# A change to a kernel

A Trainium2 kernel in raw Bass. Each change is traced through the code before it is run; then its result is given, and at the end why.

## The inputs

From the reference program:

~~~python
kernel_name = 'mk_gnn_resnorm_d4_gnn_r16_0a25a1'
~~~

The reference program's inputs, by name, type and shape:

~~~text
x: float32 [3125, 256]
src: int32 [53125]
dst: int32 [53125]
edge_type_3: int32 [53125]
edge_type_8: int32 [53125]
edge_weight: float32 [53125]
node_type_4: int32 [3125]
L0_gnn_W: float32 [256, 256]
L0_gnn_M: float32 [256, 256]
L1_gnn_W0: float32 [256, 256]
L1_gnn_al0: float32 [4, 64]
L1_gnn_ar0: float32 [4, 64]
L1_gnn_b0: float32 [256]
L1_gnn_W1: float32 [256, 256]
L1_gnn_al1: float32 [4, 64]
L1_gnn_ar1: float32 [4, 64]
L1_gnn_b1: float32 [256]
L2_gnn_W_Q: float32 [3, 4, 8, 32, 32]
L2_gnn_W_K: float32 [3, 4, 8, 32, 32]
L2_gnn_W_V: float32 [3, 4, 8, 32, 32]
L2_gnn_W_E: float32 [3, 3, 8, 32, 32]
L2_gnn_mu: float32 [3, 8, 3]
L2_gnn_Wo: float32 [3, 256, 256]
L2_gnn_bo: float32 [3, 256]
L2_gnn_ln1_g: float32 [3, 256]
L2_gnn_ln1_b: float32 [3, 256]
L2_gnn_ln2_g: float32 [3, 256]
L2_gnn_ln2_b: float32 [3, 256]
L2_gnn_w1: float32 [3, 256, 1024]
L2_gnn_b1: float32 [3, 1024]
L2_gnn_w2: float32 [3, 1024, 256]
L2_gnn_b2: float32 [3, 256]
L2_gnn_out_g: float32 [256]
L2_gnn_out_b: float32 [256]
L3_gnn_weight: float32 [8, 8192]
~~~

## The kernel

This version passes the check below. Parts that the changes do not touch are left out, as marked.

~~~python
from collections import namedtuple
from contextlib import ExitStack, contextmanager
import numpy as np
import concourse.bass as bass
from concourse import mybir
F32 = mybir.dt.float32
BF16 = mybir.dt.bfloat16
I32 = mybir.dt.int32
ALU = mybir.AluOpType
ACT = mybir.ActivationFunctionType
AX = mybir.AxisListType
P = 128
# ... lines 13 to 18 left out
HD = 8
EP, EJ = 128, 416
RG, RP = 4, 104
SORT_J = 16
# ... lines 23 to 28 left out
BODY = 8
# ... lines 30 to 32 left out
WC = P // HD
NW = CH // WC
NWS = -(-CHS // WC)
REC = 8
F_SRC, F_I3, F_I8, F_W, F_LO, F_DST = range(6)
LG = 4
# ... lines 39 to 49 left out
class Link:
    def __init__(self, eng, sem, idle=None):
        self.idle = idle
        self.eng, self.sem, self.base, self.n, self.i, self.per = eng, sem, 0, 0, None, 0
    def do(self, ins):
        ins.then_inc(self.sem, 1)
        self.n += 1
        return self.n
    def wait(self, at=None):
        v = self.base + (self.n if at is None else at)
        self.eng.wait_ge(self.sem, v if self.i is None else self.i * self.per + v)
# ... lines 61 to 74 left out
def build(nc, io):
# ... lines 76 to 97 left out
    ident = keep("ident", [P, P])
# ... lines 99 to 108 left out
    def stage():
        with nc.cleanup_on_exit():
            with ExitStack() as st:
                class S:
# ... lines 113 to 116 left out
                    def sem(self, name):
                        return nc.alloc_semaphore(nc.make_name(name, True))
# ... lines 119 to 131 left out
    with stage() as s:
        s_c, s_z, s_i = s.sem("c"), s.sem("z"), s.sem("i")
        io_i = s.sb("io_i", [P, P], I32)
        io_p = s.sb("io_p", [P, 1], I32)
        with nc.Block() as blk:
            @blk.gpsimd
            def _(e):
                nc.gpsimd.iota(io_i[:, :], pattern=[[1, P]], base=0, channel_multiplier=0).then_inc(s_i, 1)
                nc.gpsimd.iota(io_p[:, :], pattern=[[0, 1]], base=0, channel_multiplier=1).then_inc(s_i, 1)
                nc.gpsimd.memset(ident[:, :], 0.0).then_inc(s_z, 1)
# ... lines 142 to 153 left out
    with ExitStack() as sorting:
        def skeep(name, shape, dt=F32):
            return sorting.enter_context(nc.sbuf_tensor(name, shape, dt))
        R = skeep("R", [EP, EJ, REC])
        hi_c = skeep("hi_c", [EP, EJ])
        oh_hi = skeep("oh_hi", [EP, EJ, T], BF16)
        with stage() as s:
# ... lines 161 to 166 left out
            s_in, s_p, s_r, s_v, s_t, s_pad, s_fill, s_d, s_si = (s.sem(n) for n in ("in", "p", "r", "v", "t", "pad", "fill", "d", "si"))
            most, whole = (RG - 1) * RP * EP, (EJ - 1) * EP
            with nc.Block() as blk:
# ... lines 170 to 207 left out
                def _(e):
# ... lines 209 to 229 left out
                    for f in range(7):
                        e.wait_ge(s_t, f + 1)
                        o = hi_c[:, :] if f == 6 else R[:, :, f]
# ... lines 233 to 237 left out
                def _(e):
                    e.wait_ge(s_r, 1)
                    for f in range(7):
                        for g in range(RG):
                            last = nc.tensor.transpose(ptr[f][:, g * RP:(g + 1) * RP],
                                                       rows[:, f, g * EP:(g + 1) * EP], ident[0:RP, 0:RP])
                        last.then_inc(s_t, 1)
        pref = skeep("pref", [P, T, EJ + 1])
        with stage() as s:
            oh = s.sb("oh", [EP, 2, SORT_J, P], BF16)
            pc = [s.ps(f"pc{k}", [P, 512]) for k in range(2)]
            s_o, s_m, s_e = (s.sem(n) for n in ("o", "m", "e"))
            with nc.Block() as blk:
                @blk.vector
                def _(e):
                    e.sem_inc(s_m, 2)
                    def step(u, par, i):
                        e.wait_ge(s_m, u + 1)
                        nc.vector.tensor_tensor(oh[:, par, :, :], bc(iota_row[0:EP, :], 1, SORT_J),
                                                bc(R[:, bass.ds(u * SORT_J, SORT_J), F_LO], 2, P), ALU.is_equal
# ... lines 258 to 260 left out
                def _(e):
                    def step(u, par, i):
                        e.wait_ge(s_o, u + 1)
                        e.wait_ge(s_e, u + 1)
                        for k in range(SORT_J):
                            last = nc.tensor.matmul(pc[par][:, k * T:(k + 1) * T], oh[:, par, k, :],
                                                    oh_hi[:, bass.ds(u * SORT_J + k, 1), :].rearrange("p a t -> p (a t)"),
                                                    start=True, stop=True)
                        last.then_inc(s_m, 1)
                    steps(e, NSORT, step)
                @blk.scalar
                def _(e):
                    e.sem_inc(s_e, 2)
                    def step(u, par, i):
                        e.wait_ge(s_m, u + 3)
                        nc.scalar.copy(pref[:, :, bass.ds(u * SORT_J + 1, SORT_J)],
                                       pc[par][:, 0:SORT_J * T].rearrange("p (j t) -> p t j", t=T)).then_inc(s_e, 1)
                    steps(e, NSORT, step)
        with stage() as s:
# ... lines 280 to 289 left out
            below = s.sb("below", [P, 2 * LG, T])
# ... lines 291 to 301 left out
            s_vp, s_up, s_tp, s_mp, s_pr, s_qt, s_qm = (s.sem(n) for n in ("vp", "up", "tp", "mp", "pr", "qt", "qm"))
            s_qp, s_qn, s_ts, s_kt = (s.sem(n) for n in ("qp", "qn", "ts", "kt"))
            drow = s.sb("drow", [EP, 2, SORT_J, EP], I32)
            ab = s.sb("ab", [EP, SORT_J, P], BF16)
            oh = s.sb("oh", [EP, SORT_J, P], BF16)
# ... lines 307 to 323 left out
            px = s.ps("px", [P, 512])
            py = s.ps("py", [P, 512])
# ... lines 326 to 328 left out
            s_tri, s_o, s_t, s_a, s_l, s_v, s_f, s_r, s_go, s_out = (
                s.sem(n) for n in ("tri", "o", "t", "a", "l", "v", "f", "r", "go", "out"))
            s_w, s_xt, s_xe, s_py, s_pw, s_ey, s_ew, s_ti, s_tz, s_tr, s_tt, s_ab = (
                s.sem(n) for n in ("w", "xt", "xe", "py", "pw", "ey", "ew", "ti", "tz", "tr", "tt", "ab"))
            s_d = [s.sem("d0"), s.sem("d1")]
            s_yo = [s.sem("yo0"), s.sem("yo1")]
            with nc.Block() as blk:
# ... lines 336 to 367 left out
                def _(e):
# ... lines 369 to 379 left out
                    def turn(u):
# ... lines 381 to 383 left out
                        for k in range(SORT_J):
                            last = nc.tensor.transpose(pt[k // 8][:, k % 8, 0:EP], oh[:, k, :], ident_b[0:EP, 0:EP])
                        last.then_inc(s_t, 1)
                    def rows(u):
                        if u:
                            e.wait_ge(s_xe, u)
                        for h in range(2):
                            last = nc.tensor.transpose(px[:, h * P:(h + 1) * P], X[:, u, h * P:(h + 1) * P], ident[:, :])
                        last.then_inc(s_xt, 1)
                    def tables_of(u):
# ... lines 394 to 399 left out
                        if u == 2:
                            e.wait_ge(s_ts, 1)
                            e.wait_ge(s_tr, 1)
                            nc.tensor.transpose(pty[:, 0:T], ty_r[:, :], ident[0:T, 0:T]).then_inc(s_tt, 1)
# ... lines 404 to 408 left out
                    nc.tensor.matmul(pty[:, T:2 * T], ones[:, :], tot[:, :], start=True, stop=True).then_inc(s_mp, 1)
# ... lines 410 to 429 left out
                def _(e):
# ... lines 431 to 437 left out
                    def match(u):
                        for k in range(SORT_J):
                            last = nc.scalar.activation(ab[:, k, :], iota_row[0:EP, :], ACT.Abs, scale=-1.0,
                                                        bias=R[:, u * SORT_J + k, F_LO:F_LO + 1])
# ... lines 442 to 445 left out
                        nc.scalar.activation(oh[:, :, :], ab[:, :, :], ACT.Relu, scale=-1.0, bias=1.0).then_inc(s_o, 1)
# ... lines 447 to 453 left out
                    def columns(u):
                        e.wait_ge(s_xt, u + 1)
                        nc.scalar.copy(xT[:, u % 2, :], px[:, 0:D]).then_inc(s_xe, 1)
# ... lines 457 to 471 left out
                def _(e):
# ... lines 473 to 478 left out
                    e.wait_ge(s_mp, 1)
# ... lines 480 to 491 left out
                    for u in range(NSORT):
                        j0 = u * SORT_J
                        last = u == NSORT - 1
                        L.step(nc.vector.tensor_copy(dcol[:, :], R[:, j0:j0 + SORT_J, F_DST]))
                        if u == 0:
                            e.wait_ge(s_up, 4)
                            B.do(nc.vector.tensor_tensor(own[:, 0, :], send[0:T, 1:T + 1], ident[0:T, 0:T], ALU.mult))
# ... lines 499 to 502 left out
                        if u == 2:
# ... lines 504 to 508 left out
                            B.do(nc.vector.scalar_tensor_tensor(odd[:, :], pairs[:, :], 2.0, chunks[:, :], ALU.mult, ALU.subtract))
                            B.step(nc.vector.tensor_tensor_scan(pend[:, :], zero[:, :], pairs[:, :], 0.0, ALU.add, ALU.add))
                            B.step(nc.vector.tensor_tensor(own[:, 1, :], pend[0:T, :], ident[0:T, 0:T], ALU.mult))
# ... lines 512 to 521 left out
                        if u == 5:
                            for g in range(LG):
                                B.do(nc.vector.scalar_tensor_tensor(below[:, g, :], pend[:, :], at[:, 1, g:g + 1], odd[:, :],
                                                                    ALU.is_le, ALU.mult, accum_out=less[:, 0, g:g + 1]))
                                B.do(nc.vector.scalar_tensor_tensor(below[:, LG + g, :], pend[:, :], at[:, 2, g:g + 1], odd[:, :],
                                                                    ALU.is_equal, ALU.mult, accum_out=less[:, 1, g:g + 1]))
                            B.wait()
                            B.step(nc.vector.scalar_tensor_tensor(less[:, 1, :], less[:, 1, :], float(CH), less[:, 0, :],
                                                                  ALU.mult, ALU.subtract))
# ... lines 531 to 556 left out
                def _(e):
# ... lines 558 to 571 left out
                    for u in range(NSORT):
                        e.wait_ge(s_r, u + 1)
                        e.sem_inc(s_go, 1)
                        for j in range(u * SORT_J, (u + 1) * SORT_J):
                            nc.gpsimd.indirect_dma_start(
                                out=rec, out_offset=bass.IndirectOffsetOnAxis(ap=slot[:, j:j + 1], axis=0),
                                in_=R[:, j, :], in_offset=None).then_inc(s_out, 16)
# ... lines 579 to 584 left out
    neg_i = keep("neg_i", [P, P])
    def tables(es, pair):
        nw, n, steps_ = (NW, CH, PAIRS) if pair else (NWS, CHS, CHS)
        own = lambda name, shape, dt=F32: es.enter_context(nc.sbuf_tensor(nc.make_name(name, True), shape, dt))
        return Lay(nw, pair, own("tile_", [1, steps_], I32), own("lo_", [P, n]), lo_row_p if pair else lo_row_s,
                   own("pen", [P, nw, P + 1], BF16), own("link", [P, nw, 2 * LH], BF16))
    def tiles_at(engine, table, i, n):
        _, vals = nc.values_load_multi_w_load_instructions(
            table[0:1, bass.ds(i, n)], engines=[engine], min_val=0, max_val=T - 1,
            skip_runtime_bounds_check_because="they come from a minimum with T - 1")
        return vals
    def order(text):
# ... lines 597 to 604 stand in the diff
        order_v = ORDER_V_DOTS if dots else ORDER_V_SUMS
        order_t = ORDER_T_DOTS if dots else ORDER_T_SUMS
        RW, LOB = 4, 3
        NQ, UC = WC // 4, 2 if lay.pair else 1
        NU, NB = WC // UC, 3 if dots else 5
        QU, HU = NU // NQ, NU // 2
        NEAR = WC - 4
        NP, NS = (2 * NQ, NU) if dots else (2, NQ)
# ... lines 613 to 616 left out
        with stage() as s:
# ... lines 618 to 631 left out
            oh = scratch[:, 0:2 * WC * P].rearrange("p (b c n) -> p b c n", b=2, c=WC)
# ... lines 633 to 635 left out
            FR, S1 = tail[:, 0:2 * P], tail[:, 2 * P:3 * P]
            F, R = FR[:, 0:P], FR[:, P:2 * P]
            oht = s.sb("oht", [P, LOB, NHALF], BF16)
            scw = s.sb("scw", [P, 2, HD, WC])
            inF, inR, outF, outR = (s.sb(n, [P, 2, LH]) for n in ("inF", "inR", "outF", "outR"))
            colF, colR = (s.sb(n, [P, 32]) for n in ("colF", "colR"))
            dg = s.sb("dg", [P, 2])
            G = s.sb("G", [P, HD // 2, 2])
            gr = s.sb("gr", [1, HD])
            facs = s.sb("facs", [P, 2, HD])
            if plus is not None:
                bb = s.sb("bb", [P, D])
                s_bb = s.sem("bb")
            pq = [s.ps(f"pq{k}", [P, 512]) for k in range(3 if dots else 1)]
# ... lines 650 to 662 stand in the diff
                @blk.sync
                def _(e):
                    if plus is not None:
                        e.dma_start(bb[:, :], plus[1].unsqueeze(0).to_broadcast([P, D])).then_inc(s_bb, 16)
                    for k in range(2 * nw - (NQ - quads(nw - 1)) // 2):
                        if k >= LOB:
                            e.wait_ge(s_q, NP // 2 * (k - LOB + 1))
                        e.dma_start(oht[:, k % LOB, :], lo_row[:, k * NHALF:(k + 1) * NHALF].to_broadcast([P, NHALF])
                                    ).then_inc(s_lo[k % LOB], 16)
                @blk.gpsimd
                def _(e):
                    for w in range(nw):
                        for q in range(quads(w)):
                            if dots and w >= RW - 1:
                                e.wait_ge(s_pp, (w + 3 - RW) * NU + QU * (q + 1))
                            elif w >= RW:
                                e.wait_ge(s_pp, (w + 2 - RW) * NS + q + 1)
                            if dots and w:
                                e.wait_ge(s_mul, 3 + (w - 1) * NP + 2 * q + 2)
                            if w >= (1 if dots else RW):
                                e.sem_inc(s_go, 1)
# ... lines 684 to 689 left out
                def _(e):
                    e.sem_inc(s_pp, 2 * NS)
                    def tiles(w):
                        return tiles_at(mybir.EngineType.PE, lay.tile, w * NU, QU * quads(w))
                    def qhalf(w, tl, p):
                        k = w * NP + p
                        e.wait_ge(s_ev, 2 * w + p // 4 + 1)
                        e.wait_ge(s_mul, k + 1)
# ... lines 698 to 703 left out
                        last.then_inc(s_q, 1)
                    def qrows(w, tl, q):
# ... lines 706 to 709 left out
                        e.wait_ge(s_ev, 2 * w + q // 2 + 1)
                        if q == 0:
                            e.wait_ge(s_red, w + 2)
                        for c in range(4 * q, 4 * q + 4):
                            lhs = oht[:, (2 * w + q // 2) % LOB, (c % 8) * P:(c % 8 + 1) * P]
                            last = nc.tensor.matmul(pq[0][:, c * 3 * HD:(c + 1) * 3 * HD], lhs,
                                                    Qs[:, bass.ds(tl[c], 1), :, :].rearrange("p a r d -> p (a r d)"),
                                                    start=True, stop=True)
                        if q % 2:
                            last.then_inc(s_q, 1)
                    def T1(w):
                        if w:
# ... lines 722 to 731 stand in the diff
                                         start=True, stop=True).then_inc(s_Gm, 1)
                    def T5(w):
                        e.wait_ge(s_eg, w + 1)
                        last = nc.tensor.transpose(ex_t, S1, ident[:, :])
# ... lines 736 to 741 stand in the diff
                        nc.tensor.matmul(fac, first_row, neg_r[:, :], start=False, stop=False)
                        nc.tensor.matmul(fac, first_row, gr[:, :], start=False, stop=True).then_inc(s_fac, 1)
                    def agg(w, n):
                        if n % HU == 0:
                            e.wait_ge(s_oh, 2 * w + n // HU + 1)
                        if n == 0:
                            e.wait_ge(s_ex, w + 1)
                        if dots and n == NU - 1:
                            e.wait_ge(s_mp, w + 1)
                        elif n % QU == 0:
                            e.wait_ge(s_m, w * NQ + n // QU + 1)
                        e.wait_ge(s_acc, w * NU + n + 1)
                        for c in range(UC):
                            last = nc.tensor.matmul(pp[(w * NU + n) % NB][:, 0:W8], oh[:, w % 2, UC * n + c, :], one(w, UC * n + c, 0, W8),
                                                    start=(c == 0), stop=(c == UC - 1))
                        if n % US == US - 1:
                            last.then_inc(s_pp, 1)
# ... lines 759 to 761 left out
                    for r in range(nw + 2):
                        for kind, p in order_t:
                            if kind == "l" and r + 1 < nw:
                                tn = tiles(r + 1)
                            elif kind == "Q" and 0 < r < nw and p < quads(r):
                                qrows(r, tl, p)
                            elif kind == "h" and 0 < r < nw:
                                qhalf(r, tl, p)
                            elif kind == "n" and r + 1 < nw:
                                qhalf(r + 1, tn, p)
                            elif kind == "G" and r >= 2:
                                for n in units(p):
# ... lines 774 to 780 stand in the diff
                    def columns(k):
                        e.wait_ge(s_lo[k % LOB], 16 * (k // LOB + 1))
                        nc.scalar.activation(oht[:, k % LOB, :], oht[:, k % LOB, :], ACT.Abs, scale=-1.0, bias=part_c[:, :]
                                             ).then_inc(s_ac, 1)
                        e.wait_ge(s_ac, k + 1)
                        nc.scalar.activation(oht[:, k % LOB, :], oht[:, k % LOB, :], ACT.Relu, scale=-1.0, bias=1.0
                                             ).then_inc(s_ev, 1)
                    def rows(w, h):
                        e.wait_ge(s_pp, w * NS + NS // 2 * (h + 1))
                        for c in range(8 * h, 8 * h + 8):
                            last = nc.scalar.activation(oh[:, w % 2, c, :], iota_row[:, :], ACT.Abs, scale=-1.0,
                                                        bias=lo_s[:, w * WC + c:w * WC + c + 1])
                        last.then_inc(s_ab, 1)
                        e.wait_ge(s_ab, 2 * w + h + 1)
                        half = oh[:, w % 2, 8 * h:8 * h + 8, :]
                        nc.scalar.activation(half, half, ACT.Relu, scale=-1.0, bias=1.0).then_inc(s_oh, 1)
                    def own_share(w):
                        e.wait_ge(s_ex, w + 1)
                        for c in (WC - 2, WC - 1):
                            for h in range(HD):
                                v = one(w, c, h * HW, (h + 1) * HW)
# ... lines 802 to 810 stand in the diff
                            nc.scalar.copy(span(w, 0, NEAR, D, W8), ex[:, 0:NEAR, :])
                            nc.scalar.copy(span(w, NEAR, WC, D, W8), ex[:, NEAR:WC, :]).then_inc(s_ex, 1)
                        else:
                            e.wait_ge(s_fac, w + 1)
                            nc.scalar.copy(span(w, 0, WC, D, W8), ex).then_inc(s_ex, 1)
                            nc.scalar.copy(facs[:, w % 2, :], fac).then_inc(s_fc, 1)
                    def factors(w):
                        e.wait_ge(s_fac, w + 1)
                        nc.scalar.copy(facs[:, w % 2, :], fac).then_inc(s_fc, 1)
# ... lines 820 to 837 left out
                def _(e):
                    C, M = Link(e, s_d), Link(e, s_ma)
                    e.sem_inc(s_mul, 3 if dots else 2)
                    e.sem_inc(s_red, 2)
# ... lines 842 to 849 left out
                    def dot(w, p):
                        q, k = p // 2, w * NP + p
                        e.wait_ge(s_g[w % RW][q], 64 * (w // RW + 1))
                        e.wait_ge(s_red, w * NQ + q + 1)
                        e.wait_ge(s_q, k + 1)
                        nc.vector.tensor_tensor(prod[:, q % 2, p % 2 * 2:p % 2 * 2 + 2, :], span(w, 2 * p, 2 * p + 2, at_k, at_k + D),
                                                pq[k % 3][:, :].rearrange("p (c d) -> p c d", c=2), ALU.mult).then_inc(s_mul, 1)
                    def red(w, q):
                        e.wait_ge(s_mul, 3 + w * NP + 2 * q + 2)
                        nc.vector.tensor_reduce(scw[:, w % 2, :, 4 * q:4 * q + 4].rearrange("p h c -> p c h"),
                                                prod[:, q % 2, :, :].rearrange("p c (h x) -> p c h x", h=HD),
                                                AX.X, ALU.add).then_inc(s_red, 1)
                    def leaky(w):
                        for q in range(quads(w)):
                            e.wait_ge(s_g[w % RW][q], 64 * (w // RW + 1))
                        e.wait_ge(s_q, 2 * w + quads(w) // 2)
                        sc = scw[:, w % 2, :, :]
                        nc.vector.tensor_reduce(sc, pq[0][:, 0:3 * P].rearrange("p (c r h) -> p h c r", r=3, h=HD), AX.X, ALU.add
                                                ).then_inc(s_mul, 1)
                        e.wait_ge(s_mul, 2 * w + 3)
                        nc.vector.tensor_tensor(sc, span(w, 0, WC, at_k, at_k + HD).rearrange("p c h -> p h c"), sc, ALU.add
                                                ).then_inc(s_mul, 1)
                        e.wait_ge(s_mul, 2 * w + 4)
                        nc.vector.scalar_tensor_tensor(sc, sc, 0.2, sc, ALU.mult, ALU.max).then_inc(s_red, 1)
# ... lines 874 to 877 left out
                    def D1(w):
                        C.base, C.n = c_base + w * c_per, 0
                        e.wait_ge(s_T1, w + 1)
                        C.do(nc.vector.tensor_tensor_scan(F, pen[:, w, 0:P], sc_t, -BIG, ALU.add, ALU.max))
                        C.do(nc.vector.tensor_tensor_scan(R[:, ::-1], pen[:, w, 1:P + 1][:, ::-1], sc_t[:, ::-1], -BIG,
                                                          ALU.add, ALU.max))
                    def D2(w):
# ... lines 885 to 895 left out
                        C.wait(6)
                        C.do(nc.vector.transpose(two(colR[:, :]), at_c(outR, 3)))
                        C.do(nc.vector.tensor_copy(inF[:, :, 0], outF[:, :, 2 * WC]))
                        C.wait(7)
                        C.do(nc.vector.tensor_tensor_scan(F, pen[:, w, 0:P], sc_t, colF[:, 0:1], ALU.add, ALU.max))
                        C.do(nc.vector.tensor_tensor(dg[:, :], outF[:, :, 1], outR[:, :, 2], ALU.subtract))
                    def D3(w):
                        C.wait(10)
                        nc.vector.tensor_tensor_scan(R[:, ::-1], pen[:, w, 1:P + 1][:, ::-1], F[:, ::-1], colR[:, 0:1],
                                                     ALU.add, ALU.max).then_inc(s_max, 1)
# ... lines 906 to 911 stand in the diff
                        e.wait_ge(s_fc, w + 1)
                        e.wait_ge(s_acc, w * NU + NB)
                        fac = facs[:, w % 2, :]
                        a = acc[:, bass.ds(tl[0], 1), :].rearrange("p a d -> p (a d)")
                        av = a[:, 0:D].rearrange("p (h x) -> p h x", h=heads)
                        M.do(nc.vector.tensor_tensor(av, av, bc(fac[:, 0:heads], 2, D // heads), ALU.mult))
                        M.do(nc.vector.tensor_tensor(a[:, D:W8], a[:, D:W8], fac, ALU.mult))
                        assert M.n == m_per
                    def weigh(w, c0, c1):
                        if c0 == 0:
                            e.wait_ge(s_ex, w + 1)
                        v = span(w, c0, c1, 0, D).rearrange("p c (h x) -> p c h x", h=heads)
                        ex = ex_t.rearrange("p (h c) -> p c h", h=HD)[:, c0:c1, 0:heads]
                        return nc.vector.tensor_tensor(v, v, bc(ex, 3, D // heads), ALU.mult)
                    def add(w, tl, p):
                        if p == 0:
                            M.wait()
                        e.wait_ge(s_pp, (w + 2) * NS + p // US + 1)
                        e.wait_ge(s_acc, w * NU + (p + NB))
                        a = acc[:, bass.ds(tl[p], 1), :].rearrange("p a d -> p (a d)")
                        nc.vector.tensor_tensor(a, a, pp[(w * NU + p) % NB][:, 0:W8], ALU.add).then_inc(s_acc, 1)
                    def tiles(w):
                        return tiles_at(mybir.EngineType.DVE, lay.tile, w * NU, QU * quads(w))
                    for r in range(nw + 2):
                        b = r - 2
                        for kind, p in order_v:
                            if kind == "s" and r < nw:
                                dot(r, p)
                            elif kind == "R" and r < nw:
                                red(r, p)
# ... lines 942 to 947 left out
                            elif kind == "W" and b >= 0 and p < quads(b):
                                weigh(b, 4 * p, 4 * p + (2 if dots and p == NQ - 1 else 4)).then_inc(s_m, 1)
# ... lines 950 to 960 left out
    RB = 4
    BP = BODY // 2
    def sum_edges(idx, table, lo_s, tile_, w_s=None, sort=None):
        with stage() as s:
            ring = s.sb("ring", [P, RB, BP, 2, D])
            oh = s.sb("oh", [P, RB, BODY, P])
            ab = s.sb("ab", [P, 2, BODY, P], BF16)
            pp = [s.ps(f"pp{k}", [P, 512]) for k in range(2 * BP)]
            s_oh, s_p, s_v, s_ab, s_rl, s_go = (s.sem(n) for n in ("oh", "p", "v", "ab", "rl", "go"))
            if sort:
                rt = s.sb("rt", [P, LG, P * REC])
                rtp = oh[:, :, :, :].rearrange("p b c e -> p b (c e)")
# ... lines 973 to 989 left out
                (s_in, s_ip, s_t, s_tp, s_w, s_gr, s_pv, s_y, s_yp, s_r, s_l, s_b, s_lo, s_lop, s_src, s_los, s_h, s_ld, s_lp, s_kt,
                 s_pn, s_x, s_xp) = (s.sem(n) for n in (
                     "in", "ip", "t", "tp", "w", "gr", "pv", "y", "yp", "r", "l", "b", "lo", "lop", "src", "los", "h", "ld", "lp", "kt",
# ... lines 993 to 998 left out
                assert bank_s < len(pp) and bank_p <= len(pp)
            s_g = [[s.sem(f"g{b}{k}") for k in range(BP)] for b in range(RB)]
# ... lines 1001 to 1003 left out
            with nc.Block() as blk:
# ... lines 1005 to 1035 left out
                def _(e):
# ... lines 1037 to 1043 left out
                    for p in range(CHS // 2):
                        b, k = p // BP % RB, p % BP
                        if p >= RB * BP:
                            e.wait_ge(s_p, p + 1)
                            e.sem_inc(s_go, 1)
# ... lines 1049 to 1054 left out
                def _(e):
                    if sort:
                        e.wait_ge(s_in, 32)
                        for k, f in enumerate((F_SRC, F_LO, F_DST, F_I8, F_W)):
                            for g, n in enumerate(LNS):
                                last = nc.tensor.transpose(pp[k][:, g * P:g * P + n], field(rt, g, n, f), ident[0:n, 0:n])
                            last.then_inc(s_t, 1)
                        e.wait_ge(s_x, 1)
                        for w in range(NWS):
                            last = nc.tensor.matmul(pp[w // 4][:, (w % 4) * P:(w % 4 + 1) * P],
                                                    dsth[:, w, :, :].rearrange("p h c -> p (h c)"), change[:, :], start=True, stop=True)
                            if w % 4 == 3 or w == NWS - 1:
                                last.then_inc(s_gr, 1)
                        e.wait_ge(s_ip, 64)
                        for k, f in enumerate((F_I3, F_LO, F_DST)):
                            if k:
                                e.wait_ge(s_pv, k)
                            for g, n in enumerate(LN):
                                last = nc.tensor.transpose(pp[(k + 7) % 8][:, g * P:g * P + n], field(rtp, g, n, f), ident[0:n, 0:n])
                            last.then_inc(s_tp, 1)
                        e.wait_ge(s_xp, 1)
                        for w in range(NW):
                            last = nc.tensor.matmul(pp[w // 4][:, (w % 4) * P:(w % 4 + 1) * P],
                                                    dsth[:, w, :, :].rearrange("p h c -> p (h c)"), change[:, :], start=True, stop=True)
                            if w % 4 == 3 or w == NW - 1:
                                last.then_inc(s_gr, 1)
                        e.wait_ge(s_pv, bank_s + bank_p)
                        for nw, parts, at in ((NWS, part_s, 0), (NW, part_p, part_s)):
                            e.wait_ge(s_l, 2 if at else 1)
                            for k in range(parts):
                                n = min(LW, nw - LW * k)
                                nc.tensor.matmul(pp[(at + k) % 8][:, 0:n * 2 * LH], ones_r[:, :],
# ... lines 1087 to 1089 left out
                    def step(u, b, i):
                        e.wait_ge(s_oh, u + 1)
                        for k in range(BP):
                            bank = pp[b % 2 * BP + k]
                            e.wait_ge(s_g[b][k], i * 32 + 32)
                            e.wait_ge(s_v, u * BODY + 2 * (k + 1))
                            for c in range(2):
                                last = nc.tensor.matmul(bank[:, c * D:(c + 1) * D], oh[:, b, 2 * k + c, :],
# ... lines 1098 to 1101 left out
                def _(e):
                    if sort:
# ... lines 1104 to 1115 left out
                        e.wait_ge(s_gr, bank_s)
                        nc.scalar.copy(dsth, bc(dstp[:, :].rearrange("p (w c) -> p w c", c=WC), 2, HD)).then_inc(s_xp, 1)
                    def step(u, b, i):
# ... lines 1119 to 1124 left out
                        if w_s is None:
                            nc.scalar.activation(oh[:, b, :, :], ab[:, b % 2, :, :], ACT.Relu, scale=-1.0, bias=1.0).then_inc(s_oh, 1)
                        else:
# ... lines 1128 to 1130 left out
                            for c in range(BODY):
                                last = nc.scalar.activation(oh[:, b, c, :], ab[:, b % 2, c, :], ACT.Copy,
                                                            scale=w_s[:, bass.ds(u * BODY + c, 1)])
                            last.then_inc(s_oh, 1)
                    bodies(e, NBODY, step)
                @blk.vector
                def _(e):
                    if sort:
# ... lines 1139 to 1149 left out
                        L.do(nc.vector.tensor_scalar(neg_i[:, :], ident[:, :], -1.0, None, ALU.mult))
# ... lines 1151 to 1154 left out
                        L.do(nc.vector.tensor_copy(change[:, 0:1], ident[:, 0:1]))
                        L.do(nc.vector.tensor_tensor(change[:, 1:P], ident[:, 1:P], ident[:, 0:P - 1], ALU.subtract))
                        e.wait_ge(s_t, 1)
                        nc.vector.tensor_copy(idx[:, :], pp[0][:, 0:CHS]).then_inc(s_src, 1)
                        e.wait_ge(s_t, 2)
                        nc.vector.tensor_copy(lo_s[:, :], pp[1][:, 0:CHS]).then_inc(s_los, 1)
                        for k, o in ((2, dstc), (3, idx8_c), (4, w_c)):
                            e.wait_ge(s_t, k + 1)
                            L.do(nc.vector.tensor_copy(o[:, 0:CHS], pp[k][:, 0:CHS]))
# ... lines 1164 to 1170 left out
                        def breaks(a, nw, k, at):
                            n = min(4, nw - 4 * k)
                            e.wait_ge(s_gr, at + k + 1)
                            v = pp[k][:, 0:n * P].rearrange("p (w e) -> p w e", e=P)
# ... lines 1175 to 1186 left out
                        def spread(a, nw, parts, at):
                            for k in range(parts):
                                n = min(LW, nw - LW * k)
                                e.wait_ge(s_b, at + k + 1)
                                L.do(nc.vector.tensor_copy(a[:, LW * k:LW * k + n, :].rearrange("p w e -> p (w e)"),
                                                           pp[(at + k) % 8][:, 0:n * 2 * LH]))
                        for k in range(bank_s):
                            breaks(pen, NWS, k, 0).then_inc(s_pv, 1)
                        for k, o in ((0, idx3_i), (1, lop), (2, dstp)):
                            e.wait_ge(s_tp, k + 1)
                            L.do(nc.vector.tensor_copy(o[:, :], pp[(k + 7) % 8][:, 0:CH]))
# ... lines 1198 to 1216 left out
                    def step(u, b, i):
                        tl = tiles_at(mybir.EngineType.DVE, tile_, u * BODY, BODY)
                        for k in range(BP):
                            e.wait_ge(s_p, u * BP + (k + 1 + RB * BP))
                            for c in range(2):
                                e.wait_ge(s_v, u * BODY + (2 * k + c + 4 * BP))
                                a = acc[:, bass.ds(tl[2 * k + c], 1), 0:D].rearrange("p a d -> p (a d)")
                                nc.vector.tensor_tensor(a, a, pp[b % 2 * BP + k][:, c * D:(c + 1) * D], ALU.add).then_inc(s_v, 1)
# ... lines 1225 to 1230 left out
    def z_stage(first, name, Qs):
        src = X if first else H
        ok = lambda t: 0 <= t < T
        with stage() as s:
# ... lines 1235 to 1240 left out
            s_o = [s.sem(f"o{k}") for k in range(3)]
# ... lines 1242 to 1248 left out
            px = [s.ps(f"px{k}", [P, 512]) for k in range(2)]
            po = [s.ps(f"po{k}", [P, 512]) for k in range(2)]
            (s_w, s_ww, s_v, s_va, s_sq, s_rs, s_x, s_t, s_xe, s_m, s_z, s_er, s_y, s_z0, s_ez) = (s.sem(n) for n in (
                "w", "ww", "v", "va", "sq", "rs", "x", "t", "xe", "m", "z", "er", "y", "z0", "ez"))
            with nc.Block() as blk:
# ... lines 1254 to 1270 left out
                def _(e):
                    for u in range(T + 1):
# ... lines 1273 to 1280 left out
                        if ok(t):
# ... lines 1282 to 1289 left out
                            last.then_inc(s_m, 1)
                @blk.scalar
                def _(e):
                    for u in range(-1, T + 4):
# ... lines 1294 to 1297 left out
                        if not first and ok(t):
# ... lines 1299 to 1301 left out
                            nc.scalar.activation(Z[:, t % 3, :], Z[:, t % 3, :], ACT.Exp, scale=-1.0).then_inc(s_ez, 1)
                        t = u - 2
                        if ok(t):
                            e.wait_ge(s_t, t + 1)
                            if t >= 2:
                                e.wait_ge(s_m, t - 1)
                            nc.scalar.copy(xT[:, t % 2, :], px[t % 2][:, 0:D]).then_inc(s_xe, 1)
                        t = u - 3
                        if ok(t):
                            e.wait_ge(s_m, t + 1)
# ... lines 1312 to 1316 left out
                def _(e):
# ... lines 1318 to 1321 left out
                    for u in range(-1, T + 2):
                        if first:
# ... lines 1324 to 1328 left out
                            if ok(t):
# ... lines 1330 to 1333 left out
                                nc.vector.tensor_scalar(X[:, t, :], X[:, t, :], mv[:, t, 0:1], rs[:, t:t + 1],
                                                        ALU.subtract, ALU.mult).then_inc(s_x, 1)
# ... lines 1336 to 1361 left out
    def gnn1(src_i, lay):
        for first, name, plus in ((True, "0", (X, io["L1_gnn_b0"])), (False, "1", (H, io["L1_gnn_b1"]))):
            with ExitStack() as es:
                Qs = es.enter_context(nc.sbuf_tensor(nc.make_name("Qs", True), [P, T, 3, HD], BF16))
                z_stage(first, name, Qs)
                scratch = es.enter_context(nc.sbuf_tensor(nc.make_name("scratch", True), [P, (2 * WC + 3) * P], F32))
# ... lines 1368 to 1374 left out
    def dense_stage(l, nxt, Qs=None, idx8_i=None, w_s=None, lay=None, lo_s=None, tile_=None):
        front, end = l is not None, nxt is None
        with stage() as s:
# ... lines 1378 to 1380 left out
            s_v, s_xm, s_f, s_xt, s_gm, s_kv, s_q, s_h, s_z, s_q0 = (s.sem(n) for n in (
                "v", "xm", "f", "xt", "gm", "kv", "q", "h", "z", "q0"))
            s_sq = s.sem("sq")
            if front:
# ... lines 1385 to 1402 left out
                s_bo, s_g2, s_kh = s.sem("bo"), s.sem("g2"), s.sem("kh")
                s_hl = [s.sem(f"hl{k}") for k in range(T // KT)]
                was = keep_x if l == 0 else keep_h
                (s_wo, s_gb, s_w1, s_w2, s_n, s_ta, s_xa, s_b, s_hb, s_pb, s_va, s_rc, s_l1, s_r1, s_tc, s_xc, s_d, s_ge, s_e,
                 s_pe) = (s.sem(n) for n in ("wo", "gb", "w1", "w2", "n", "ta", "xa", "b", "hb", "pb", "va", "rc", "l1", "r1",
                                             "tc", "xc", "d", "ge", "e", "pe"))
            else:
# ... lines 1410 to 1414 left out
                s_kx, s_y, s_z0, s_ez, s_va, s_kt = (s.sem(n) for n in ("kx", "y", "z0", "ez", "va", "kt"))
            if not end:
# ... lines 1417 to 1426 left out
                s_wp, s_wq, s_mu, s_t, s_e2, s_m2, s_wt = (s.sem(n) for n in ("wp", "wq", "mu", "t", "e2", "m2", "wt"))
                s_o = [s.sem("o0"), s.sem("o1")]
                pt, po = tail[0], tail[1:4]
            else:
# ... lines 1431 to 1434 left out
                s_kx, s_w3, s_x, s_x3, s_y, s_fx, s_xx, s_g3, s_cd, s_ca = (
                    s.sem(n) for n in ("kx", "w3", "x", "x3", "y", "fx", "xx", "g3", "cd", "ca"))
                s_kt = s.sem("kt")
                s_ho = [s.sem(f"ho{k}") for k in range(NHS)]
# ... lines 1439 to 1449 left out
            with nc.Block() as blk:
# ... lines 1451 to 1573 left out
                def _(e):
# ... lines 1575 to 1636 left out
                    def G(t):
# ... lines 1638 to 1712 left out
                def _(e):
# ... lines 1714 to 1751 left out
                    def KV(t):
                        if t >= 2:
                            e.wait_ge(s_o[t % 2], 32 * (t // 2))
                            e.wait_ge(s_q, t - 1)
# ... lines 1756 to 1773 left out
                    for u in steps_:
                        t = u + 1
                        if not front and ok(t):
# ... lines 1777 to 1779 left out
                            nc.scalar.activation(Z[:, t % 3, :], Z[:, t % 3, :], ACT.Exp, scale=-1.0).then_inc(s_ez, 1)
# ... lines 1781 to 1815 left out
                def _(e):
# ... lines 1817 to 1821 left out
                    def QR(t):
                        e.wait_ge(s_q0, t + 1)
                        q0 = kv[:, t % 2, 0, :, :].rearrange("p h x -> p (h x)")
                        nc.vector.tensor_tensor(q1[:, :], q0, Qs[:, t, 0, :], ALU.subtract).then_inc(s_q, 1)
                        e.wait_ge(s_q, t + 1)
# ... lines 1827 to 1841 left out
                    for u in steps_:
# ... lines 1843 to 1880 left out
                        if not front:
# ... lines 1882 to 1896 left out
                            if u >= 5 and u % 5 == 0 and u <= T:
# ... lines 1898 to 1900 left out
                                for t in range(u - 5, u):
                                    nc.vector.tensor_scalar(H[:, t, :], X[:, t, :], mv[:, t, 0:1], rs0[:, t:t + 1],
                                                            ALU.subtract, ALU.mult).then_inc(s_h, 1)
# ... lines 1904 to 1907 left out
                        if front and k1 > k0:
# ... lines 1909 to 1928 left out
                            if end and ok(t4):
                                nc.vector.tensor_scalar(X[:, t4, :], X[:, t4, :], mva[:, par, 3, 0:1], rs[:, par, 3:4],
                                                        ALU.subtract, ALU.mult).then_inc(s_x, 1)
# ... lines 1932 to 1956 left out
    def gnn3():
# ... lines 1958 to 1964 left out
        with stage() as s:
# ... lines 1966 to 1968 left out
            s_v, s_va, s_sq, s_rs, s_x, s_y, s_o = (s.sem(n) for n in ("v", "va", "sq", "rs", "x", "y", "o"))
            NG = T // KT
            OWN = 2
            with nc.Block() as blk:
# ... lines 1973 to 2005 left out
                def _(e):
# ... lines 2007 to 2025 left out
                    for t in range(T - OWN, T):
                        nc.vector.tensor_scalar(X[:, t, :], acc[:, t, 0:D], mv[:, t, 0:1], rs[:, t:t + 1],
                                                ALU.subtract, ALU.mult).then_inc(s_y, 1)
# ... lines 2029 to 2055 left out
~~~

## The check

Each version is built for the chip and then run in the instruction-level simulator with its race detector on. The run must end, and the outputs must be finite and agree with the reference within bounds. A version can fail by a data race, a semaphore race, a deadlock, NaN or inf, wrong values, a read of memory that it has not written, or a refusal by the build. The simulator fills memory that was never written with NaN and refuses most reads of bytes that still belong to an earlier tile. The race detector takes semaphore waits and drains, with what follows from them, as order. Queue order serves between TensorE's matmuls and transposes, except in the row-tile case below; on another engine it does not order a compute instruction's write after an earlier compute instruction's read, whatever the distance. It also counts as data races, when nothing orders them, two engines on one PSUM bank and 32-partition quadrant, reads included; two matmuls from different row tiles of one tiling mode into one bank and quadrant; and two Pool instructions in which different Q7 cores both read or both write the same 16 partitions, the cores being counted from each operand's start partition. A wait on an engine's compute instruction covers its earlier compute instructions. Most reads of SBUF or PSUM bytes last written under another tensor's name are refused, padding included.

## Change 1, to the kernel above

~~~diff
--- before.py
+++ after.py
@@ -597,8 +597,8 @@
         return [(x[0], int(x[1:] or 0)) for x in text.split()]
     ORDER_V_DOTS = order("W0 s0 s1 P6 R0 W1 P7 s2 s3 t D1 A0 R1 W2 D2 A1 W3 D3 A2 s4 s5 R2 A3 s6 s7 A4 R3 A5")
     ORDER_V_SUMS = order("W0 P12 P13 W1 P14 P15 W2 t D1 A0 A1 D2 A2 W3 A3 D3 A4 A5 B A6 A7 A8 A9 A10 A11 L")
-    ORDER_T_DOTS = order("l C1 G0 h3 h4 G1 G2 h5 h6 G3 G4 C2 C3 h7 C4 G5 C5 n0 G6 n1 G7 n2")
-    ORDER_T_SUMS = order("l G0 C1 G1 Q0 Q1 G2 Q2 Q3 G3 G4 C2 C3 G5 C4 C5 G6 G7")
+    ORDER_T_DOTS = order("l C1 G0 h3 h4 G1 G2 h5 h6 G3 G4 C3 h7 C4 G5 C5 n0 G6 n1 G7 n2")
+    ORDER_T_SUMS = order("l G0 C1 G1 Q0 Q1 G2 Q2 Q3 G3 G4 C3 G5 C4 C5 G6 G7")
     def attend(Qs, heads, row, at_k, idx, table, scratch, lay, plus=None):
         dots = heads == HD
         nw, pen, link, lo_s, lo_row = lay.nw, lay.pen, lay.link, lay.lo, lay.lo_row
@@ -650,13 +650,13 @@
             pp = [s.ps(f"pp{k}", [P, 512]) for k in range(NB)]
             pc = s.ps("pc", [P, 512])
             px = s.ps("px", [P, 512])
-            sc_t, diff, ex_t = pc[:, 0:P], pc[:, P:2 * P], px[:, 2 * P:3 * P]
+            sc_t, ex_t = pc[:, 0:P], px[:, 2 * P:3 * P]
             ratio_row, fac = pc[0:1, 3 * P:3 * P + HD], pc[:, 3 * P + HD:3 * P + 2 * HD]
             (s_go, s_oh, s_ev, s_q, s_mul, s_red, s_T1, s_G, s_Gm, s_eg, s_T5, s_fac, s_fc, s_ex, s_m, s_pp,
              s_acc, s_d, s_ma, s_ab, s_ac, s_max) = (s.sem(n) for n in (
                  "go", "oh", "ev", "q", "mul", "red", "T1", "G", "Gm", "eg", "T5", "fac", "fc", "ex", "m", "pp",
                  "acc", "d", "ma", "ab", "ac", "max"))
-            s_mp = s.sem("mp")
+            s_mp, s_df, s_gr = s.sem("mp"), s.sem("df"), s.sem("gr")
             s_g = [[s.sem(f"g{b}{q}") for q in range(NQ)] for b in range(RW)]
             s_lo = [s.sem(f"lo{k}") for k in range(LOB)]
             with nc.Block() as blk:
@@ -722,10 +722,6 @@
                             e.wait_ge(s_fc, w)
                         e.wait_ge(s_red, ((w + 1) * NQ + 2) if dots else w + 3)
                         nc.tensor.transpose(sc_t, scw[:, w % 2, :, :].rearrange("p h c -> p (h c)"), ident[:, :]).then_inc(s_T1, 1)
-                    def below(w):
-                        e.wait_ge(s_max, w + 1)
-                        nc.tensor.matmul(diff, scw[:, w % 2, :, :].rearrange("p h c -> p (h c)"), ident[:, :], start=True, stop=False)
-                        nc.tensor.matmul(diff, neg_i[:, :], R, start=False, stop=True)
                     def ratio(w):
                         e.wait_ge(s_G, w + 1)
                         nc.tensor.matmul(ratio_row, one_c[:, :], G[:, :, :].rearrange("p k h -> p (k h)"),
@@ -736,6 +732,7 @@
                         if dots:
                             last.then_inc(s_T5, 1)
                     def factor(w):
+                        e.wait_ge(s_gr, w + 1)
                         e.wait_ge(s_oh, 2 * w + 1)
                         first_row = oh[0:1, w % 2, 0, :]
                         nc.tensor.matmul(fac, one_r[:, :], one_r[:, 0:HD], start=True, stop=False)
@@ -774,7 +771,7 @@
                                     if n < count(r - 2):
                                         agg(r - 2, n)
                             elif kind == "C" and 0 < r <= nw:
-                                (T1, below, ratio, T5, factor)[p - 1](r - 1)
+                                {1: T1, 3: ratio, 4: T5, 5: factor}[p](r - 1)
                         tl = tn
                 @blk.scalar
                 def _(e):
@@ -802,9 +799,10 @@
                                 last = nc.scalar.activation(v, v, ACT.Copy, scale=one(w, c, D + h, D + h + 1))
                         last.then_inc(s_mp, 1)
                     def weights(w):
+                        e.wait_ge(s_df, w + 1)
+                        nc.scalar.activation(S1, S1, ACT.Exp).then_inc(s_eg, 1)
                         e.wait_ge(s_Gm, w + 1)
-                        nc.scalar.activation(S1, diff, ACT.Exp)
-                        nc.scalar.activation(gr[:, :], ratio_row, ACT.Exp).then_inc(s_eg, 1)
+                        nc.scalar.activation(gr[:, :], ratio_row, ACT.Exp).then_inc(s_gr, 1)
                         ex = ex_t.rearrange("p (h c) -> p c h", h=HD)
                         if dots:
                             e.wait_ge(s_T5, w + 1)
@@ -906,6 +904,8 @@
                         C.wait(11)
                         nc.vector.scalar_tensor_tensor(G[:, :, :], bc(dg[:, :], 1, HD // 2), 0.0, mine[:, :, :], ALU.min, ALU.mult
                                                        ).then_inc(s_G, 1)
+                        e.wait_ge(s_max, w + 1)
+                        nc.vector.tensor_tensor(S1, sc_t, R, ALU.subtract).then_inc(s_df, 1)
                         assert C.n == c_per, C.n
                     def rescale(w, tl):
                         M.base, M.n = w * m_per, 0
~~~

### Trace

1. The hunks, in order.
   - The order strings lose `C2` for PE, in both DOTS and SUMS.
   - The `diff` view `pc[:, P:2 * P]` goes. Semaphores `s_df` and `s_gr` are added.
   - `below(w)` goes, with its `e.wait_ge(s_max, w + 1)` and two matmuls into `pc`.
   - `factor` gains a wait on `s_gr`.
   - The `C` dispatch becomes a dict over 1, 3, 4, 5.
   - `weights` waits on `s_df`, does Exp in place on `S1` with `s_eg`, then waits on `s_Gm` and writes `gr` with `s_gr`.
   - `D3` gains a wait on `s_max` and `tensor_tensor(S1, sc_t, R, ALU.subtract)` with `s_df`. It reads PSUM `pc` and SBUF `R`, and writes SBUF `S1`.

2. Order strings and dispatch. Both strings hold C1, C3, C4 and C5 once each, and the dict has exactly those keys. T1, ratio, T5 and factor therefore run once per window w = r-1. This closes.

3. Is the new DVE operand set legal? `sc_t` is the single PSUM input and `R` and `S1` are SBUF views of `tail`, all [128, 128]. The Trainium skill's PSUM page allows one PSUM tensor input per VectorE instruction. `sc_t` was written by the T1 transpose, and D1 waits `s_T1 >= w + 1`. `R` is finished by the scan that increments `s_max`, and the new op waits `s_max >= w + 1`. Values: sc - R is what the two matmuls formed. Legal and written.

4. Does S1 have a write-after-read hazard?
   - For w = 0, DVE writes S1 and takes `s_df` to 1. ScalarE waits 1, does Exp in place, and takes `s_eg` to 1. PE T5(0) waits 1 and reads.
   - For w = 1, the DVE write follows D1(1), which waits `s_T1 >= 2`. T1(1) is issued by PE in the round after T5(0), and a wait on it covers T5(0).
   - The same holds for any middle window, and the last window has no successor.

   Ordered through `s_T1`.

5. Is `gr` ordered? ScalarE writes it after `s_Gm >= w + 1`, so after ratio(w), which PE issues after factor(w-1) has read the old `gr`. factor(w) waits `s_gr >= w + 1`. Both directions are covered.

6. Is there a cycle of waits? DVE D3 waits for its own `s_max`. ScalarE waits for `s_df`, then `s_Gm`. PE ratio waits for `s_G`, T5 for `s_eg`, factor for `s_gr`. For w = 0 the chain is D3 → S1 → Exp → T5, with ratio feeding `gr` and then factor. In PE order ratio precedes T5, and ratio needs only `s_G`. No wait in the changed lines points backwards.

7. Accesses to bank `pc`. The bank holds `sc_t` in columns 0 to 127 on all partitions, `ratio_row` on partition 0 at columns 384 to 391, and `fac` at columns 392 to 399. All are in one 2 KiB bank. Who touches it around D3(w)?
   - DVE order at the end of D3: the scan of `F[:, ::-1]` with `.then_inc(s_max, 1)`, which reads SBUF only; `scalar_tensor_tensor(G...)` with `.then_inc(s_G, 1)`; the wait on `s_max`; then the new op, which reads `sc_t`.
   - PE ratio(w): `e.wait_ge(s_G, w + 1)`, then `nc.tensor.matmul(ratio_row, one_c[:, :], G...)`, which writes `pc[0:1, 384:392]`.

   Question: what keeps ratio(w) from writing while the new op reads `sc_t`? The `s_G` increment is on the G product, an instruction before the new op, so it says nothing about that op. The op's only increment is `s_df`, and PE never waits on `s_df` directly.

8. Could some other PE wait ahead of ratio imply `s_df`?
   - Round r = 1, w = 0: the `G` kinds need r >= 2 and do nothing. In DOTS, h3 to h6 wait on `s_ev` and `s_mul`. With NP = 8, `s_mul` starts at 3, and h6 needs 8·1 + 6 + 1 = 15 = 3 + 8 + 4. That is met by s0 to s3 of round 1, which stand before `D1` in `ORDER_V_DOTS`. s4 and s5, which stand after D3, are needed only by h7, and h7 comes after C3.
   - Middle round: G4 waits `s_acc >= (r-2)·NU + 5`. `add` p = 0 waits for NB = 3, so the count that releases G4 corresponds to A0 and A1, both before D3. A2 stands after D3. `s_ex`, `s_oh` and `s_m` there belong to window r-2, and the `s_m` count is met by W2, which stands before D3.
   - Last trip r = nw: the h entries are off and ratio(nw-1) is again held by `s_G` alone.
   - SUMS: NB = 5, so G4 needs no add of its own window at all. Q0 to Q3 wait on `s_ev` and on `s_red >= w + 2`, which is met by an earlier window's `leaky`.

   Nothing before ratio(w) implies that the new read is finished.

9. Did the old code have the same gap? Before, the last DVE reads of `sc_t` were the D1 and D2 scans. They come before the final scan and the G op, and the wait on `s_G` covers the engine's earlier instructions. D3 then read no PSUM, and S1 came from ScalarE after `s_Gm`. The exposure therefore arises with the new read placed after `s_G`.

10. Is it a conflict by bank and quadrant? The ratio output is on partition 0, quadrant 0 of `pc`. The `sc_t` read covers partitions 0 to 127, quadrant 0 among them. The Trainium skill's PSUM page says a TensorE write with a VectorE read on one bank and quadrant collides even at disjoint columns, and must be guarded by a semaphore per bank and quadrant. The columns 0 to 127 and 384 to 391 give no protection.

11. Remaining accesses to `pc`. ScalarE reads `ratio_row` after both `s_df` and `s_Gm`. factor writes `fac` after `s_gr`, which ScalarE raises only after `s_df`, so it is ordered after the new read. T1(w+1) comes after factor(w) on PE. Only the pair of step 7 is open.

12. Weighing. The values are right and no wait cycle shows. `S1` and `gr` are ordered. The fault is in every window from w = 0: ratio's matmul into `pc` and the DVE subtraction reading `pc` are both released once G is done, and nothing orders them. The forecast is a data race of the PSUM-bank kind, met at the first window before any output can be compared.

Verdict before the run: it fails with a data race (chance of passing: 4 in 100).

### Result

The version failed with a data race.

~~~text
PsumBankConflict: PSUM bank conflict (core 0): PE WRITE(pc_14276) and the earlier DVE READ(pc_14276) both use PSUM bank 6, partitions 0-31, and nothing orders them: the earlier instruction is DVE instruction #1306 and engine PE is only synchronized with DVE instructions through #1305.
Prior Instruction I-22546 : DVE TensorTensor wait:S[max_14299]>=1 out=[dt.float32@scratch_14254_set+4352:[[4480, 128], [1, 128]]] in=[dt.float32@pc_14276_set:[[512, 128], [1, 128]], dt.float32@scratch_14254_set+4224:[[4480, 128], [1, 128]]] op=AluOpType.subtract  update:S[df_14301]++1
Current Instruction I-16282 :  PE Matmult wait:S[G_14285]>=1 out=[dt.float32@pc_14276_set+384:[[512, 1], [1, 8]]] in=[dt.float32@G_14265_set:[[8, 128], [1, 8]], dt.float32@one_c_set:[[1, 128], [1, 1]]] start_tensor_calc=True stop_tensor_calc=True tile_size=(128, 32) tile_position=(0, 0)  update:S[Gm_14286]++1
~~~

## Trying a fix

Step 7 found this fault: the message pairs PE's `ratio_row` matmul, waiting only `G_14285>=1`, with DVE instruction #1306, the subtraction reading `sc_t`. PE is synchronized through #1305, so `s_G` misses it. A repair must make `ratio` wait for `s_df`, raised by that read.

~~~diff
--- before.py
+++ after.py
@@ -725,4 +725,5 @@
                     def ratio(w):
                         e.wait_ge(s_G, w + 1)
+                        e.wait_ge(s_df, w + 1)
                         nc.tensor.matmul(ratio_row, one_c[:, :], G[:, :, :].rearrange("p k h -> p (k h)"),
                                          start=True, stop=True).then_inc(s_Gm, 1)
~~~

The subtraction that reads `pc` raises `s_df`, so the ratio matmul can no longer overlap it, in any window or in either mode. The new risk is a wait cycle, but the subtraction needs only DVE's own `s_max` and the T1 transpose already issued. `S1`, `R` and `gr` are reused through T5, the next T1 and `s_gr`, so a second hidden race seems unlikely; left-out lines keep some doubt. Chance of passing: 91 in 100.

The patched version passed the check.

The run confirms that the order from `s_df` is enough in the simulator, and the patch was not run on a chip. It cures the fault and gives up the overlap of `ratio` with the subtraction. The kept wait on `s_G` is redundant.

The cause says a repair "must make `ratio` wait for `s_df`", but issuing the subtraction before the `G` product would also put it under `s_G`. The forecast's "needs only" is too narrow: waits such as `dot`'s `s_q` stand ahead on DVE.

## Why change 1 failed

The check and the Trainium skill's PSUM page decide the case: two engines on one bank and quadrant need an order, even at disjoint columns. Before the change, the printed reads of `sc_t` were scans ahead of the `G` product, so `s_G` covered them.

On a chip an actual overlap would raise `PSUM_COLLISION`, and colliding readers mostly get wrong data. Whether these two overlap there was not run.

The trace in hindsight. The forecast before the run was right. Steps 7 and 10 decided it.

Step 8 rests on the left-out `units(p)`. Its "G4 needs no add of its own window at all" takes G4 as unit 4. `ORDER_V_SUMS` names P12 to P15, so SUMS likely has NU = 16 and G4 likely covers units 8 and 9. Unit 9 would need `s_acc` at 10, five adds past 5, which includes A4, after `D3`.

Step 8's "Nothing before ratio(w)" and step 12's "in every window" are therefore unproved for the SUMS windows after the first, the last trip included, since `agg` runs there too. Window 0 has no `agg` ahead of its ratio, so the finding stands.

The DOTS count for h6 holds: it needs 15 = 3 + 8 + 4. Step 8 is wrong that s4 and s5 are needed only by h7. In that round h7 needs 16, so s4 alone, and s5 is first needed by n0, which waits for 17. Both h7 and n0 stand after C3, so the finding does not change.

The pass of the patched version supports the closures on `S1`, `gr` and deadlock in steps 4 to 6, and step 11's finding that only one pair was open.

To carry over. When a PSUM read is added after an engine's semaphore increment, check every other engine that this increment releases for access to the same bank and quadrant, whatever the columns.
